# Pacing the GpSimd row gathers by the counting path's progress, a quarter of a unit at a time

A Trainium2 kernel in raw Bass, reviewed for correctness before it was run.

## The reference

~~~python
import numpy as np
import jax
import jax.numpy as jnp
def _softmax(x, axis=-1):
    return jax.nn.softmax(x, axis=axis)
def _gelu(x):
    return jax.nn.gelu(x, approximate=True)
def _silu(x):
    return jax.nn.silu(x)
def _sigmoid(x):
    return jax.nn.sigmoid(x)
def _layernorm(x, axis=-1, eps=1e-05):
    m = jnp.mean(x, axis=axis, keepdims=True)
    v = jnp.var(x, axis=axis, keepdims=True)
    return (x - m) / jnp.sqrt(v + eps)
def _scatter_add(tgt, idx, src, axis=0):
    return tgt.at[idx].add(src)
def _segment_sum(src, seg, n):
    return jax.ops.segment_sum(src, seg, n)
kernel_name = 'mk_gnn_resnorm_d1_gnn_r8_f7e9a5'
def setup_inputs(seed: int=0):
    np.random.seed(seed)
    _w = jnp.asarray
    def _rec_inputs():
        import jax
        import jax.numpy as jnp
        _gk = jax.random.key(seed)
        x = -0.000202 + 1 * jax.random.normal(jax.random.fold_in(_gk, 1), (12500, 64), jnp.float32)
        src = jax.random.randint(jax.random.fold_in(_gk, 2), (400000,), 0, 12500, jnp.int32)
        dst = jax.random.randint(jax.random.fold_in(_gk, 3), (400000,), 0, 12500, jnp.int32)
        _o = jnp.argsort(dst, stable=True)
        src = src[_o]
        dst = dst[_o]
        edge_attr_64 = -8.16379e-05 + 0.999858 * jax.random.normal(jax.random.fold_in(_gk, 12), (400000, 64), jnp.float32)
        edge_weight1 = jax.random.uniform(jax.random.fold_in(_gk, 13), (400000, 1), jnp.float32, 0.0, 0.999999)
        return (x, src, dst, edge_attr_64, edge_weight1)
    x, src, dst, edge_attr_64, edge_weight1 = _rec_inputs()
    def _L0_gnn_setup():
        import jax, jax.numpy as jnp
        import numpy as np
        N_SRC = 12500
        N_DST = 12500
        N_EDGES = 200000
        HID = 64
        key = jax.random.key(seed)
        ks = jax.random.split(key, 7)
        feat_src = jax.random.normal(ks[0], (N_SRC, HID), dtype=jnp.float32)
        review_feat = jax.random.normal(ks[1], (N_EDGES, HID), dtype=jnp.float32)
        edge_w = jax.random.uniform(ks[2], (N_EDGES, 1), dtype=jnp.float32)
        bound = float(np.sqrt(6.0 / (HID + HID)))
        node_w = jax.random.uniform(ks[3], (HID, HID), dtype=jnp.float32, minval=-bound, maxval=bound)
        review_w = jax.random.uniform(ks[4], (HID, HID), dtype=jnp.float32, minval=-bound, maxval=bound)
        src_idx = jax.random.randint(ks[5], (N_EDGES,), 0, N_SRC, dtype=jnp.int32)
        dst_idx = jax.random.randint(ks[6], (N_EDGES,), 0, N_DST, dtype=jnp.int32)
        return {'feat_src': feat_src, 'review_feat': review_feat, 'edge_w': edge_w, 'node_w': node_w, 'review_w': review_w, 'src_idx': src_idx, 'dst_idx': dst_idx}
    _L0_gnn_all = _L0_gnn_setup()
    _L0_gnn_in = {k: v for k, v in _L0_gnn_all.items() if k in ('node_w', 'review_w')}
    del _L0_gnn_all
    return {'x': x, 'src': src, 'dst': dst, 'edge_attr_64': edge_attr_64, 'edge_weight1': edge_weight1, 'L0_gnn_node_w': _L0_gnn_in['node_w'], 'L0_gnn_review_w': _L0_gnn_in['review_w']}
def reference(x, src, dst, edge_attr_64, edge_weight1, L0_gnn_node_w, L0_gnn_review_w):
    import jax
    import jax.numpy as jnp
    def _L0_gnn_ref(feat_src, review_feat, edge_w, node_w, review_w, src_idx, dst_idx):
        import jax, jax.numpy as jnp
        import numpy as np
        N_SRC = 12500
        N_DST = 12500
        N_EDGES = 200000
        HID = 64
        h = feat_src @ node_w.T
        rf = review_feat @ review_w.T
        m = (h[src_idx] + rf) * edge_w
        return jax.ops.segment_sum(m, dst_idx, num_segments=N_DST)
    x = _layernorm(x + _L0_gnn_ref(x, edge_attr_64, edge_weight1, L0_gnn_node_w, L0_gnn_review_w, src, dst), axis=-1)
    return x
_drawn_inputs = setup_inputs
def setup_inputs(seed=0):
    import zlib
    import numpy as np
    out = dict(_drawn_inputs(seed))
    spreads = {}
    factors = {}
    for name, (base, spread) in spreads.items():
        noise = np.random.default_rng([zlib.crc32(name.encode()), seed]).standard_normal(out[name].shape)
        drawn = base * np.exp(spread * noise) if base else spread * noise
        out[name] = jnp.asarray(drawn.astype(out[name].dtype))
    for name, factor in factors.items():
        out[name] = (out[name] * factor).astype(out[name].dtype)
    return out
~~~

## The kernel before

This version passed the check below.

Parts that the change does not touch are left out, as marked.

~~~python
from collections import namedtuple
from contextlib import ExitStack
import concourse.bass as bass
from concourse import mybir
ALU = mybir.AluOpType
ACT = mybir.ActivationFunctionType
F32 = mybir.dt.float32
F16 = mybir.dt.float16
BF16 = mybir.dt.bfloat16
I32 = mybir.dt.int32
U32 = mybir.dt.uint32
AX_X = mybir.AxisListType.X
P = 128
LO_BITS = 7
TILES = 25
CHUNK_SLOTS = 2
PARTS = 5
PART_BUFS = 3
WIN = 128
WIN_SHIFT = 7
GT = 18
HOT_BUFS = 3
SPAN = 7
UT = 16
SLOTS = 4
BATCH = 4
CYCLE = 16
UNITS = 116
STEPS = (2, 1, 2, 1, 2, 2, 1, 2, 1, 2)
LATE_UNITS = 4
PAD = 32
BEGUN = 2
FAR = -1000.0
LN_EPS = 1e-5
def build(nc, x, src, dst, attr, weight, node_w, review_w, out):
    NODES, F = x.shape
    EDGES = src.shape[0]
    CHUNK = P * TILES
    ALL_CHUNKS = EDGES // CHUNK
    GROUP = GT * P
    UNIT = UT * P
    COUNTED_FROM = UNITS * UNIT
    COUNTED = (EDGES - COUNTED_FROM) // P
    GROUPS = (COUNTED - 1) // GT + 1
    GT0 = COUNTED - (GROUPS - 1) * GT
    PER_PART = TILES // PARTS
    NS = GT * SPAN
    HI = (NODES - 1) // P + 1
    HALF = HI * SPAN // 2
    ROUND_GROUPS = len(STEPS)
    ROUNDS = (GROUPS - 1) // ROUND_GROUPS - 1
    BT = BATCH * UT
    BATCHES = UNITS // BATCH
    QUADS = P // PAD
    BLOCKS_U = UT // QUADS
    assert EDGES == ALL_CHUNKS * CHUNK and 2 * F == P
    assert sum(STEPS) == CYCLE and CYCLE == 4 * BATCH and SLOTS == BATCH and UNITS % BATCH == 0
    assert GROUPS - 1 == (ROUNDS + 1) * ROUND_GROUPS and UNITS == (ROUNDS + 1) * CYCLE + LATE_UNITS
    assert GT0 >= HOT_BUFS and GT % HOT_BUFS == 0 and UNITS <= P and GROUPS <= P
    assert TILES == PARTS * PER_PART and WIN == 1 << WIN_SHIFT and P == 1 << LO_BITS
    assert HI % 2 == 0 and HALF <= 512 and HI * SPAN <= 2048 and NS <= P and ALL_CHUNKS <= P
    MAX_WINDOWS = (NODES - 1) // WIN + 1
    ALL_WINDOWS = MAX_WINDOWS * ALL_CHUNKS
    late_rows = range(((UNITS - LATE_UNITS) * UNIT * NODES // EDGES - WIN) // P,
                      (UNITS * UNIT * NODES // EDGES + 2 * WIN) // P + 1)
    LATE_NODES = (late_rows[0] * P, (late_rows[-1] + 1) * P)
    J = 8
    middle = late_rows[len(late_rows) // 2]
    edges = sorted({*range(0, late_rows[0], J), late_rows[0], middle, *range(late_rows[-1] + 1, HI, J), HI})
    blocks = [(h, until - h) for h, until in zip(edges, edges[1:])]
    BLOCKS = len(blocks)
    late = [b for b, (h, _) in enumerate(blocks) if h in late_rows]
    early = [b for b in range(BLOCKS) if b not in late]
    ACT_BLOCKS = len(early) // 2 + 1
    assert late_rows[-1] + 1 < NODES // P and late_rows[0] > 0
    BY_P = NODES // P
    G_DST_DMAS = 1 + (GT - 1) // GT0 + 1
    with ExitStack() as ctx:
        def sb(name, shape, dt=F32):
            return ctx.enter_context(nc.sbuf_tensor(name, shape, dt))
        def ps(name, shape, dt=F32):
            return ctx.enter_context(nc.psum_tensor(name, shape, dt))
        def sem(name):
            return ctx.enter_context(nc.semaphore(name))
        sums = sb("sums", [P, NODES + WIN])
        rows = sb("rows", [P, SLOTS, UT, 2 * F])
        stage = [sb(f"stage{b}", [BT, 2, P], I32) for b in range(2)]
        stage_w = [sb(f"stage_w{b}", [BT, P]) for b in range(2)]
        unit_src = sb("unit_src", [BT, P])
        unit_rel = sb("unit_rel", [BT, P])
        unit_first = sb("unit_first", [BT, 1])
        first_at = sb("first_at", [BT, 2, BATCH * BLOCKS_U])
        first_mask = sb("first_mask", [BT, 2, BATCH * BLOCKS_U])
        quad_of = sb("quad_of", [BT, P])
        all_ones = sb("all_ones", [BT, P])
        part_i = sb("part_i", [P, 2], I32)
        part_f = sb("part_f", [P, 3])
        src_cols = sb("src_cols", [P, BATCH, BT], I32)
        rel_cols = sb("rel_cols", [P, BATCH, 2, BT])
        slot_dst = sb("slot_dst", [P, BATCH, BATCH * BLOCKS_U])
        unit_hot = [sb(f"unit_hot{b}", [P, UT, PAD]) for b in range(2)]
        slot_hot = [sb(f"slot_hot{b}", [P, BLOCKS_U, WIN]) for b in range(2)]
        unit_slots = [sb(f"unit_slots{b}", [P, BLOCKS_U * 2 * F]) for b in range(2)]
# ... lines 104 to 128 left out
        eps = sb("eps", [P, 1])
        group_tab = sb("group_tab", [1, GROUPS], I32)
        unit_tab = sb("unit_tab", [1, UNITS], I32)
        flag_tab = sb("flag_tab", [1, 2], I32)
        room = counts[:, :, :].rearrange("p h n -> p (h n)")
        def part(at, np_, shape, dt=F32):
# ... lines 135 to 138 left out
            flat = flat.bitcast(dt) if dt != F32 else flat
            return at + size, flat.rearrange("p (a b) -> p a b", a=shape[0])
        at, g_dst = part(0, GROUPS, [GT, P], I32)
        at, g_lo_hi = part(at, GROUPS, [2, GT])
        at, g_wide = part(at, GROUPS, [2, GT])
        at, g_bad = part(at, GROUPS, [1, 8])
        at, u_dst = part(at, UNITS, [UT, P], I32)
        at, u_lo_hi = part(at, UNITS, [2, UT])
        at, u_wide = part(at, UNITS, [2, UT])
        at, u_bad = part(at, UNITS, [1, 8])
        at, u_last = part(at, UNITS, [1, 1])
        at, slot_far = part(at, NS, [2, GT])
        at, bad_row = part(at, 1, [1, GROUPS + UNITS])
        at, u_rows = part(at, 1, [2, UNITS])
        at, g_worst = part(at, 1, [1, 2])
# ... lines 154 to 190 left out
        batch_ps = attr_ps[:, P:P + 3 * BT]
        first_ps = attr_ps[:, P + 3 * BT:P + 3 * BT + BATCH * BLOCKS_U]
        window_ps = unit_ps
        REL_COL = (W0 + 1) * GT
# ... lines 195 to 213 left out
        attr_landed = [sem(f"attr_landed{s}") for s in range(SLOTS)]
        gathers_begun = sem("gathers_begun")
        gathered = [sem(f"gathered{s}") for s in range(SLOTS)]
        unit_hot_made = sem("unit_hot_made")
# ... lines 218 to 230 left out
        scatter_ready = [sem(f"scatter_ready{q}") for q in range(PARTS)]
        part_used = [sem(f"part_used{q}") for q in range(PARTS - PART_BUFS)]
        window_summed = sem("window_summed")
        window_added = sem("window_added")
        left_ready = sem("left_ready")
        g_rows_landed = sem("g_rows_landed")
        g_attr_landed = sem("g_attr_landed")
        prepared = sem("prepared")
        prep_step = sem("prep_step")
        turned = sem("turned")
        cols_ready = sem("cols_ready")
        hot_rel_ready = sem("hot_rel_ready")
        hot_ready = sem("hot_ready")
        counted = sem("counted")
        counts_read = sem("counts_read")
        attr_read = sem("attr_read")
        x_summed = sem("x_summed")
        x_read = sem("x_read")
        slots_turned = sem("slots_turned")
        slots_read = sem("slots_read")
        slots_hot = sem("slots_hot")
        slots_multiplied = sem("slots_multiplied")
        sums_ready = sem("sums_ready")
        out_multiplied = sem("out_multiplied")
        out_added = sem("out_added")
        totals_ready = sem("totals_ready")
        centred = sem("centred")
        squared = sem("squared")
        var_ready = sem("var_ready")
        std_ready = sem("std_ready")
        rstd_ready = sem("rstd_ready")
        act_scaled = sem("act_scaled")
        pool_scaled = sem("pool_scaled")
        stored = sem("stored")
        block = ctx.enter_context(nc.Block())
        def by_partition(dram, c):
            return dram[bass.ds(c * CHUNK, CHUNK)].rearrange("(p k) -> p k", k=TILES)
        def tiles_of(g):
            return GT0 if isinstance(g, int) and g == 0 else GT
        def edges_of(g):
            if isinstance(g, int) and g == 0:
                return bass.ds(COUNTED_FROM, GT0 * P)
            return bass.ds(COUNTED_FROM + GT0 * P + (g - 1) * GROUP, GROUP)
        def tiles_before(g):
            return 0 if isinstance(g, int) and g == 0 else (g - 1) * GT + GT0
        weights = weight.rearrange("e a -> (e a)")
        def is_narrow(eng):
            return eng.value_load(flag_tab[0:1, 0:1], min_val=0, max_val=1)
        def is_calm(eng):
            return eng.value_load(flag_tab[0:1, 1:2], min_val=0, max_val=1)
        Unit = namedtuple("Unit", "u i b")
        Batch = namedtuple("Batch", "q buf stage k")
        Step = namedtuple("Step", "g units batch added")
        def unit_at(r, i):
            return Unit(r * CYCLE + i, i % CYCLE, r * BATCH + i // BATCH)
        def batch_at(r, c):
            return Batch(r * BATCH + c, c % BATCH, c % 2, r * (BATCH // 2) + c // 2)
        def round_steps(r):
            i, adds = 0, r * (CYCLE + ROUND_GROUPS) + 1
            for n, size in enumerate(STEPS):
                units = [unit_at(r, k) for k in range(i, i + size)]
                begun = [k // BATCH for k in range(i, i + size) if k % BATCH == 0]
                batch = batch_at(r, begun[0] + 2) if begun else None
                if isinstance(r, int) and batch and batch.q >= BATCHES:
                    batch = None
                yield Step(r * ROUND_GROUPS + n + 1, units, batch, adds)
                i += size
                adds += size + 1
        last_units = [unit_at(ROUNDS + 1, i) for i in range(LATE_UNITS)]
        last_adds = (ROUNDS + 1) * (CYCLE + ROUND_GROUPS) + 1
        def each_unit(eng, do):
            with eng.Fori(0, ROUNDS + 1) as r:
                for i in range(CYCLE):
                    do(unit_at(r, i))
            for unit in last_units:
                do(unit)
        def at_chunk_slot(c):
            return c, c % CHUNK_SLOTS, c // CHUNK_SLOTS
        def each_chunk(eng, do):
            with eng.Fori(0, ALL_CHUNKS // CHUNK_SLOTS) as r:
                for s in range(CHUNK_SLOTS):
                    do(r * CHUNK_SLOTS + s, s, r)
            assert ALL_CHUNKS % CHUNK_SLOTS == 1
            return do(*at_chunk_slot(ALL_CHUNKS - 1))
        @block.sync
        def _(sp):
            def load_batch(batch):
                if not isinstance(batch.q, int) or batch.q >= 2:
                    sp.wait_ge(batch_turned, batch.q - 1)
                edges = bass.ds(batch.q * (BT * P), BT * P)
                for n, dram in enumerate((src, dst)):
                    sp.dma_start(stage[batch.stage][:, n, :], dram[edges].rearrange("(t e) -> t e", e=P)
                                 ).then_inc(batch_landed[batch.stage], 16)
                sp.dma_start(stage_w[batch.stage][:, :], weights[edges].rearrange("(t e) -> t e", e=P)
                             ).then_inc(batch_landed[batch.stage], 16)
            def load_attr(unit):
                s = unit.i % SLOTS
                if not isinstance(unit.u, int) or unit.u >= SLOTS:
                    sp.wait_ge(unit_summed, unit.u - SLOTS + 1 + BEGUN)
                sp.dma_start(rows[:, s, :, F:2 * F],
                             attr[bass.ds(unit.u * UNIT, UNIT), :].rearrange("(t e) f -> e t f", e=P)
                             ).then_inc(attr_landed[s], 16)
            def load_unit(unit):
                if unit.i % BATCH == 0:
                    c = unit.i // BATCH
                    batch = Batch(unit.b + 1, (c + 1) % BATCH, (c + 1) % 2, None)
                    if not isinstance(unit.b, int) or 2 <= batch.q < BATCHES:
                        load_batch(batch)
                load_attr(unit)
            def load_chunk(c, s, r):
                sp.wait_ge(slot_free[s], r + 1)
                sp.dma_start(src_sb[:, s, :], by_partition(src, c)).then_inc(src_landed[s], 16)
                sp.dma_start(dst_sb[:, s, :], by_partition(dst, c)).then_inc(edge_landed[s], 16)
                sp.dma_start(w_sb[:, s, :], by_partition(weights, c)).then_inc(edge_landed[s], 16)
                sp.dma_start(chunk_rows[:, s, :, F:2 * F],
                             attr[bass.ds(c * CHUNK, CHUNK), :].rearrange("(p k) f -> p k f", k=TILES)
                             ).then_inc(edge_landed[s], 16)
            for c in range(2):
                load_batch(batch_at(0, c))
            sp.dma_start(u_dst, dst[0:COUNTED_FROM].rearrange("(u t e) -> u t e", t=UT, e=P)).then_inc(u_dst_loaded, 16)
            sp.dma_start(g_dst[1:GROUPS, :, :], dst[COUNTED_FROM + GT0 * P:EDGES].rearrange(
                "(g t e) -> g t e", t=GT, e=P)).then_inc(g_dst_loaded, 16)
            for t0 in range(0, GT, GT0):
                n = min(GT0, GT - t0)
                sp.dma_start(g_dst[0:1, t0:t0 + n, :], dst[COUNTED_FROM:COUNTED_FROM + n * P].rearrange(
                    "(a t e) -> a t e", a=1, e=P)).then_inc(g_dst_loaded, 16)
            sp.dma_start(w_both[:, 0:F], node_w).then_inc(w_loaded, 16)
            sp.dma_start(w_both[:, F:2 * F], review_w).then_inc(w_loaded, 16)
            for i in range(SLOTS):
                load_attr(unit_at(0, i))
            sp.wait_ge(tables_ready, 1)
            with sp.If(is_narrow(sp) == 1):
                for i in range(SLOTS, CYCLE):
                    load_unit(unit_at(0, i))
                with sp.Fori(1, ROUNDS + 1) as r:
                    for i in range(CYCLE):
                        load_unit(unit_at(r, i))
                for unit in last_units:
                    load_unit(unit)
            with sp.Else():
                for s in range(SLOTS):
                    sp.wait_ge(attr_landed[s], 16)
                    sp.wait_ge(gathered[s], 16 * UT)
                sp.dma_start(dst_i[:, 0, :], dst.rearrange("(c e) -> c e", e=CHUNK)).then_inc(chunk_dst_loaded, 16)
                each_chunk(sp, load_chunk)
            for n, b in enumerate(early + late):
                h0, j = blocks[b]
                if n < ACT_BLOCKS:
                    sp.wait_ge(act_scaled, n + 1)
                else:
                    sp.wait_ge(pool_scaled, n - ACT_BLOCKS + 1)
                whole = min(j, BY_P - h0)
                if whole:
                    sp.dma_start(out[h0 * P:(h0 + whole) * P, :].rearrange("(h l) f -> l h f", l=P),
                                 x_tab[:, h0:h0 + whole, :]).then_inc(stored, 16)
                if whole < j:
                    sp.dma_start(out[BY_P * P:NODES, :], x_tab[0:NODES - BY_P * P, BY_P, :]).then_inc(stored, 16)
            sp.wait_ge(stored, 16 * (sum(h0 < BY_P for h0, _ in blocks) + (BY_P < HI)))
        @block.gpsimd
        def _(pool):
            def gather_unit(unit):
                s, c = unit.i % SLOTS, unit.i // BATCH
                pool.wait_ge(src_ready, unit.b + 1)
                if not isinstance(unit.u, int) or unit.u >= SLOTS:
                    pool.wait_ge(unit_summed, unit.u - SLOTS + 1 + BEGUN)
                pool.sem_inc(gathers_begun, 1)
                for t in range(UT):
                    k = unit.i % BATCH * UT + t
                    pool.indirect_dma_start(
                        out=rows[:, s, t, 0:F], out_offset=None, in_=x,
                        in_offset=bass.IndirectOffsetOnAxis(ap=src_cols[:, c, k:k + 1].bitcast(U32), axis=0),
                    ).then_inc(gathered[s], 16)
            def gather_chunk(c, s, r):
                pool.wait_ge(src_landed[s], (r + 1) * 16)
                pool.wait_ge(slot_free[s], r + 1)
                pool.sem_inc(gathers_begun, 1)
                for k in range(TILES):
                    pool.indirect_dma_start(
                        out=chunk_rows[:, s, k, 0:F], out_offset=None, in_=x,
                        in_offset=bass.IndirectOffsetOnAxis(ap=src_sb[:, s, k:k + 1].bitcast(U32), axis=0),
                    ).then_inc(chunk_gathered[s][k // PER_PART], 16)
            pool.memset(ident[:, :], 0.0).then_inc(masks_made, 1)
            pool.memset(first_mask[:, 0, :], 1.0).then_inc(masks_made, 1)
            pool.memset(first_mask[:, 1, :], 0.0).then_inc(masks_made, 1)
            pool.iota(quad_of[:, :], pattern=[[1, QUADS], [0, PAD]], base=0, channel_multiplier=0,
                      allow_small_or_imprecise_dtypes=True).then_inc(masks_made, 1)
            pool.iota(part_i[:, 0:1], pattern=[[0, 1]], base=0, channel_multiplier=1).then_inc(masks_made, 1)
            pool.iota(column[:, :], pattern=[[1, WIN]], base=0, channel_multiplier=0,
                      allow_small_or_imprecise_dtypes=True).then_inc(masks_made, 1)
            pool.wait_ge(masks_made, 6)
            pool.affine_select(out=ident[:, :], in_=ident[:, :], compare_op=ALU.not_equal, fill=1.0,
                               base=0, pattern=[[-1, P]], channel_multiplier=1).then_inc(masks_made, 1)
            pool.affine_select(out=first_mask[:, 0, :], in_=first_mask[:, 0, :], compare_op=ALU.is_ge, fill=0.0,
                               base=0, pattern=[[-QUADS, BATCH * BLOCKS_U]], channel_multiplier=1
                               ).then_inc(masks_made, 1)
            pool.affine_select(out=first_mask[:, 1, :].rearrange("p (u b) -> p u b", u=BATCH),
                               in_=first_mask[:, 1, :].rearrange("p (u b) -> p u b", u=BATCH),
                               compare_op=ALU.not_equal, fill=-1.0,
                               base=0, pattern=[[-UT, BATCH], [0, BLOCKS_U]], channel_multiplier=1
                               ).then_inc(masks_made, 1)
            pool.wait_ge(masks_made, 9)
            pool.affine_select(out=first_mask[:, 0, :], in_=first_mask[:, 0, :], compare_op=ALU.is_ge, fill=0.0,
                               base=QUADS - 1, pattern=[[QUADS, BATCH * BLOCKS_U]], channel_multiplier=-1
                               ).then_inc(masks_made, 1)
            pool.memset(spread[:, :], 1.0).then_inc(pool_made, 1)
            pool.memset(fold[:, :], 0.0).then_inc(pool_made, 1)
            pool.iota(count16[:, :], pattern=[[1, HI * SPAN]], base=0, channel_multiplier=0,
                      allow_small_or_imprecise_dtypes=True).then_inc(pool_made, 1)
            pool.iota(slot_far[:, 0, :], pattern=[[-SPAN, GT]], base=0, channel_multiplier=1,
                      allow_small_or_imprecise_dtypes=True).then_inc(pool_made, 1)
            pool.wait_ge(pool_made, 4)
            pool.affine_select(out=fold[:, :], in_=fold[:, :], compare_op=ALU.not_equal, fill=1.0,
                               base=0, pattern=[[-1, F]], channel_multiplier=1).then_inc(pool_made, 1)
            pool.affine_select(out=spread[:, :], in_=spread[:, :], compare_op=ALU.is_ge, fill=0.0,
                               base=0, pattern=[[1, NS]], channel_multiplier=-SPAN).then_inc(pool_made, 1)
            pool.wait_ge(pool_made, 6)
            pool.affine_select(out=fold[:, :], in_=fold[:, :], compare_op=ALU.not_equal, fill=1.0,
                               base=-F, pattern=[[-1, F]], channel_multiplier=1).then_inc(pool_made, 1)
# ... lines 449 to 453 left out
            with pool.If(is_narrow(pool) == 1):
                for i in range(SLOTS, CYCLE):
                    gather_unit(unit_at(0, i))
                with pool.Fori(1, ROUNDS + 1) as r:
                    for i in range(CYCLE):
                        gather_unit(unit_at(r, i))
                for unit in last_units:
                    gather_unit(unit)
            with pool.Else():
                for s in range(SLOTS):
                    pool.wait_ge(attr_landed[s], 16)
                    pool.wait_ge(gathered[s], 16 * UT)
                each_chunk(pool, gather_chunk)
            for n, b in enumerate((early + late)[ACT_BLOCKS:]):
# ... lines 468 to 473 left out
        def _(dve):
# ... lines 475 to 480 left out
            def prepare_batch(batch):
                dve.wait_ge(batch_landed[batch.stage], (batch.k + 1) * 48)
                if not isinstance(batch.q, int) or batch.q >= 1:
                    dve.wait_ge(batch_turned, batch.q)
                src_i, dst_i = stage[batch.stage][:, 0, :], stage[batch.stage][:, 1, :]
# ... lines 486 to 494 left out
            def make_unit_hot(unit):
                h, k = unit.i % 2, unit.i % BATCH * UT
                dve.wait_ge(batch_read, unit.b + 1)
                dve.wait_ge(unit_summed, unit.u - 1 + BEGUN)
                hot = unit_hot[h][:, :, 0:SPAN]
                rel, w = (rel_cols[:, unit.i // BATCH, n, k:k + UT].unsqueeze(2).to_broadcast([P, UT, SPAN])
                          for n in range(2))
                dve.tensor_tensor(hot, column[:, 0:SPAN].unsqueeze(1).to_broadcast([P, UT, SPAN]), rel, ALU.is_equal
                                  ).then_inc(unit_hot_made, 1)
                dve.wait_ge(unit_hot_made, unit.u * 2 + 1)
                dve.tensor_tensor(hot, hot, w, ALU.mult).then_inc(unit_hot_made, 1)
            def make_slot_hot(unit):
                k = unit.i % BATCH * BLOCKS_U
                dve.wait_ge(batch_read, unit.b + 1)
                dve.wait_ge(unit_multiplied, unit.u - 1 + BEGUN)
                dve.tensor_tensor(slot_hot[unit.i % 2][:, :, :],
                                  column[:, :].unsqueeze(1).to_broadcast([P, BLOCKS_U, WIN]),
                                  slot_dst[:, unit.i // BATCH, k:k + BLOCKS_U].unsqueeze(2).to_broadcast(
                                      [P, BLOCKS_U, WIN]), ALU.is_equal).then_inc(slot_hot_made, 1)
            def copy_unit(unit):
# ... lines 515 to 522 left out
            def add_chunk(c, s, r, first=None):
# ... lines 524 to 531 left out
                with dve.Fori(first, until) as w:
# ... lines 533 to 546 left out
                    to = nc.s_assert_within(
                        base + (w - first) * WIN, 0, NODES - 1, skip_runtime_bounds_check_because=
                        "a chunk's last window begins at or before its largest dst, which is a node")
                    dve.tensor_tensor(sums[:, bass.ds(to, WIN)], sums[:, bass.ds(to, WIN)],
                                      window_ps[:, 0:WIN], ALU.add).then_inc(window_added, 1)
                dve.sem_inc(slot_free[s], 1)
                return until
            def make_chunk_tables():
                dve.wait_ge(chunk_dst_loaded, 16)
# ... lines 556 to 571 left out
                for s in range(CHUNK_SLOTS):
                    dve.sem_inc(slot_free[s], 1)
                dve.sem_inc(window_added, 1)
                dve.sem_inc(left_ready, 1)
                dve.sem_inc(chunk_tables, 1)
            def prepare(g):
                nt = tiles_of(g)
                dve.wait_ge(g_rows_landed, (g + 1) * 48)
                if not (isinstance(g, int) and g == 0):
                    dve.wait_ge(turned, g)
                src_i, dst_i, w_i = g_idx[0:nt, 0, :], g_idx[0:nt, 1, :], g_w[0:nt, :]
                cut, pack, parts = w_cut[0:nt, :, :], packed[0:nt, :, :], hi_lo[0:nt, :, :]
# ... lines 584 to 598 left out
            def make_hot(g, tiles):
                n0 = tiles_before(g)
                for t in tiles:
                    h = t % HOT_BUFS
                    if t >= HOT_BUFS:
                        dve.wait_ge(counted, n0 + t - HOT_BUFS + 1)
                    dve.tensor_scalar(hot_key[h][:, :], count16[:, :], cols[:, KEY, t:t + 1], None, ALU.is_equal)
                    made = dve.scalar_tensor_tensor(
# ... lines 607 to 609 left out
            def begin_hot(g):
                dve.wait_ge(cols_ready, g + 1)
                n0, nt = tiles_before(g), tiles_of(g)
                if not (isinstance(g, int) and g == 0):
                    dve.wait_ge(counted, n0)
                rel = hot_rel[:, 0:nt, :]
                dve.tensor_tensor(rel, column[:, 0:SPAN].unsqueeze(1).to_broadcast([P, nt, SPAN]),
# ... lines 617 to 663 left out
            def sums_are_ready(adds):
                dve.wait_ge(added, adds)
                dve.sem_inc(sums_ready, 1)
            dve.wait_ge(masks_made, 6)
            step(dve.tensor_scalar(part_i[:, 1:2], part_i[:, 0:1], QUADS - 1, None, ALU.bitwise_and))
# ... lines 669 to 721 left out
            dve.wait_ge(rows_turned, 1)
            at_ = GROUPS + UNITS
            dve.tensor_copy(bad_row[:, 0, :], row_ps[0:1, 0:at_])
            dve.tensor_copy(group_tab[:, :], row_ps[0:1, at_:at_ + GROUPS])
            dve.tensor_copy(u_rows, row_ps[0:1, at_ + GROUPS:at_ + GROUPS + 2 * UNITS].rearrange(
                "p (a u) -> p a u", a=2))
            step(dve.tensor_copy(unit_tab[:, :], row_ps[0:1, at_ + GROUPS:at_ + GROUPS + UNITS]))
            dst_of_late = u_rows[:, :, UNITS - LATE_UNITS:UNITS]
            dve.tensor_scalar(calm[:, 0, :], dst_of_late[:, 0, :], float(LATE_NODES[0]), None, ALU.is_ge)
# ... lines 731 to 745 left out
            with dve.If(narrow == 1):
# ... lines 747 to 753 left out
                def step_of(at, ahead):
# ... lines 755 to 772 left out
                    make_slots_hot(g)
                    if not (isinstance(g, int) and g == GROUPS - 1):
                        prepare(g + 1)
                        if at.batch:
# ... lines 777 to 785 left out
                total_nodes()
                add_slots(GROUPS - 1, last_adds)
                make_slot_hot(last_units[0])
                make_unit_hot(last_units[1])
                make_slot_hot(last_units[1])
                dve.wait_ge(x_summed, GROUPS)
                calm_now = is_calm(dve)
                with dve.If(calm_now == 1):
# ... lines 794 to 805 left out
                with dve.If(calm_now == 0):
                    dve.sem_inc(sums_ready, 1)
                    finish(early, 0)
            with dve.Else():
# ... lines 810 to 812 left out
                dve.wait_ge(window_added, until + 1)
                dve.sem_inc(sums_ready, 2)
                finish(early, 0)
            finish(late, len(early))
        @block.scalar
        def _(act):
# ... lines 819 to 834 left out
            def read_cols(g):
                act.wait_ge(turned, g + 1)
                if not isinstance(g, int) or g >= 1:
                    act.wait_ge(slots_hot, g)
                nt = tiles_of(g)
# ... lines 840 to 846 left out
            def read_counts(g, tiles):
                n0 = tiles_before(g)
                for t in tiles:
                    act.wait_ge(counted, n0 + t + 1)
                    if t == 0 and not (isinstance(g, int) and g == 0):
                        act.wait_ge(x_summed, g)
                    act.activation(
                        counts[:, :, t * SPAN:(t + 1) * SPAN].rearrange("p (a h) d -> p a h d", a=2),
# ... lines 855 to 864 left out
            def read_x_sums(g):
                act.wait_ge(x_summed, g + 1)
                ns = tiles_of(g) * SPAN
                act.activation(x_sums[:, 0:ns], x_sums_ps[:, 0:ns], ACT.Copy).then_inc(x_read, 1)
            act.sem_inc(unit_copied, BEGUN)
            load_rows(0)
            load_attr(0)
# ... lines 872 to 881 left out
            with act.If(is_narrow(act) == 1):
# ... lines 883 to 890 left out
                def step_of(at):
# ... lines 892 to 898 left out
                    read_attr(g)
                    if not (isinstance(g, int) and g == GROUPS - 1):
                        load_attr(g + 1)
                        if at.batch:
                            read_batch(at.batch)
                        read_cols(g + 1)
                        if not (isinstance(g, int) and g == GROUPS - 2):
                            load_rows(g + 2)
                    read_x_sums(g)
# ... lines 908 to 910 left out
                for at in round_steps(ROUNDS):
                    step_of(at)
                read_slots(GROUPS - 1)
            def square_and_root(n):
                h0, j = blocks[(early + late)[n]]
# ... lines 916 to 933 left out
        def _(pe):
            def turn_batch(batch):
                pe.wait_ge(batch_prepared, batch.q + 1)
                if not isinstance(batch.q, int) or batch.q >= 1:
                    pe.wait_ge(batch_read, batch.q)
                    pe.wait_ge(src_ready, batch.q)
# ... lines 940 to 944 left out
            def sum_unit(unit):
                s, h = unit.i % SLOTS, unit.i % 2
                pe.wait_ge(unit_hot_made, unit.u * 2 + 2)
                pe.wait_ge(attr_landed[s], (unit.b + 1) * 16)
                pe.wait_ge(gathered[s], (unit.b + 1) * (16 * UT))
                pe.wait_ge(unit_copied, unit.u + BEGUN)
                for b in range(BLOCKS_U):
# ... lines 952 to 964 left out
            def sum_chunk(c, s, r, first=None):
# ... lines 966 to 968 left out
                with pe.Fori(first, until) as w:
                    pe.wait_ge(edge_landed[s], (r + 1) * 48)
                    pe.wait_ge(window_added, w + 1)
                    for k in range(TILES):
# ... lines 973 to 976 left out
                        done = pe.matmul(window_ps[:, 0:WIN], chunk_rows[:, s, k, :],
                                         scatter[:, q % PART_BUFS, i * WIN:(i + 1) * WIN],
                                         start=(k == 0), stop=(k == TILES - 1))
                        if i == PER_PART - 1 and q < PARTS - PART_BUFS:
                            done.then_inc(part_used[q], 1)
                    done.then_inc(window_summed, 1)
                return until
            def turn_cols(g):
                pe.wait_ge(prepared, g + 1)
                if not isinstance(g, int) or g >= 1:
                    pe.wait_ge(cols_ready, g)
                nt = tiles_of(g)
                pe.matmul(turn_ps[0:nt * SPAN, REL_COL:REL_COL + 1], spread[0:nt, 0:nt * SPAN], tile_first[0:nt, 0:1],
                          start=True, stop=True)
                for q in range(W0):
                    pe.transpose(turn_ps[:, q * GT:q * GT + nt], packed[0:nt, q, :], ident[0:nt, 0:nt])
                pe.transpose(turn_ps[:, W0 * GT:W0 * GT + nt], g_w[0:nt, :], ident[0:nt, 0:nt]).then_inc(turned, 1)
            def count_tiles(g, tiles):
                n0 = tiles_before(g)
                for t in tiles:
                    h, b = t % HOT_BUFS, t % 2
                    pe.wait_ge(hot_ready, n0 + t + 1)
                    if t % 2 == 0:
                        until = min(t + 2, tiles_of(g))
                        pe.matmul(attr_ps[0:(until - t) * F, t * SPAN:until * SPAN],
                                  g_attr[:, t:until, :].rearrange("p t f -> p (t f)"),
                                  hot_rel[:, t:until, :].rearrange("p t d -> p (t d)"), start=True, stop=True)
                    if not (isinstance(g, int) and n0 + t < 2):
                        pe.wait_ge(counts_read, n0 + t - 1)
                    for i in range(3):
                        for a in range(2):
                            last = pe.matmul(count_ps[b][:, a, 0:HALF], hot_lo[h][:, i, :],
                                             hot_key[h][:, a * HALF:(a + 1) * HALF], start=(i == 0), stop=(i == 2))
                    last.then_inc(counted, 1)
            def wait_attr(g):
                pe.wait_ge(g_attr_landed, (g + 1) * 16)
                if not isinstance(g, int) or g >= 1:
                    pe.wait_ge(attr_read, g)
            def sum_x(g, batch=None):
                ns = tiles_of(g) * SPAN
                pe.wait_ge(counts_read, tiles_before(g) + tiles_of(g))
                if not isinstance(g, int) or g >= 1:
                    pe.wait_ge(slots_read, g)
                for hi in range(HI):
                    if hi == HI // 2:
                        if batch:
                            pe.wait_ge(attr_read, g + 1)
                            turn_batch(batch)
                        if not (isinstance(g, int) and g == GROUPS - 1):
                            turn_cols(g + 1)
                    half = hi % 2
                    done = pe.matmul(x_sums_ps[half * F:(half + 1) * F, 0:ns], x_tab[:, hi, :], counts[:, hi, 0:ns],
                                     start=(hi < 2), stop=(hi >= HI - 2))
                done.then_inc(x_summed, 1)
            def turn_slots(g):
                pe.wait_ge(x_read, g + 1)
# ... lines 1033 to 1042 left out
            def multiply_out(which, before, ready):
                pe.wait_ge(sums_ready, ready)
                for n, b in enumerate(which, before):
# ... lines 1046 to 1051 left out
                    last.then_inc(out_multiplied, 1)
            pe.sem_inc(unit_summed, BEGUN)
            pe.sem_inc(unit_multiplied, BEGUN)
            pe.wait_ge(masks_made, 10)
            turn_batch(batch_at(0, 0))
# ... lines 1057 to 1059 left out
            at_ = 0
            for col, n in ((g_bad[:, 0, 7:8], GROUPS), (u_bad[:, 0, 7:8], UNITS), (g_lo_hi[:, 0, 0:1], GROUPS),
                           (u_lo_hi[:, 0, 0:1], UNITS), (u_last[:, 0, :], UNITS)):
                turned_row = pe.matmul(row_ps[0:1, at_:at_ + n], col, ident[0:n, 0:n], start=True, stop=True)
# ... lines 1064 to 1069 left out
            with pe.If(is_narrow(pe) == 1):
# ... lines 1071 to 1098 left out
                run_steps(ROUNDS)
                turn_slots(GROUPS - 1)
                multiply_slots(GROUPS - 1, last_adds)
                calm_now = is_calm(pe)
                with pe.If(calm_now == 1):
# ... lines 1104 to 1124 left out
INPUTS = ["x", "src", "dst", "edge_attr_64", "edge_weight1", "L0_gnn_node_w", "L0_gnn_review_w"]
def kernel(**inputs):
# ... lines 1127 to 1131 left out
    for name in INPUTS:
        a = np.ascontiguousarray(inputs[name])
        arrays[name] = a
        args.append(nc.dram_tensor(name, a.shape, mybir.dt.from_np(a.dtype), kind="ExternalInput").ap())
    out = nc.dram_tensor("out", arrays["x"].shape, F32, kind="ExternalOutput").ap()
    build(nc, *args, out)
    result = run_bass_kernel_spmd(nc, [arrays], core_ids=[0])
    return result.results[0]["out"]
~~~

## The change

The indirect gathers of `x` rows used to be issued as soon as a slot of `rows` was free, so sixteen came in a burst. The change splits each unit's sixteen gathers into four quarters. Each quarter is held until the TensorE counting path has reached a matching point, about two units (`LEAD = 8` quarters) ahead of average consumption. `wait_progress` turns a quarter's place in the round into a wait on `x_summed`, `counted` or `turned`, using measured fractions of a step (`AT_FIRST`, `AT_TILE`), so the gathers spread evenly beside the other DMA traffic.

~~~diff
--- before.py
+++ after.py
@@ -27,8 +27,12 @@
 CYCLE = 16
 UNITS = 116
 STEPS = (2, 1, 2, 1, 2, 2, 1, 2, 1, 2)
 LATE_UNITS = 4
+QUARTERS = 4
+LEAD = 8
+AT_FIRST = 0.09
+AT_TILE = 0.034
 PAD = 32
 BEGUN = 2
 FAR = -1000.0
 LN_EPS = 1e-5
@@ -277,13 +281,13 @@
         def is_narrow(eng):
             return eng.value_load(flag_tab[0:1, 0:1], min_val=0, max_val=1)
         def is_calm(eng):
             return eng.value_load(flag_tab[0:1, 1:2], min_val=0, max_val=1)
-        Unit = namedtuple("Unit", "u i b")
+        Unit = namedtuple("Unit", "u i b r")
         Batch = namedtuple("Batch", "q buf stage k")
         Step = namedtuple("Step", "g units batch added")
         def unit_at(r, i):
-            return Unit(r * CYCLE + i, i % CYCLE, r * BATCH + i // BATCH)
+            return Unit(r * CYCLE + i, i % CYCLE, r * BATCH + i // BATCH, r)
         def batch_at(r, c):
             return Batch(r * BATCH + c, c % BATCH, c % 2, r * (BATCH // 2) + c // 2)
         def round_steps(r):
             i, adds = 0, r * (CYCLE + ROUND_GROUPS) + 1
@@ -387,15 +391,29 @@
                     sp.dma_start(out[BY_P * P:NODES, :], x_tab[0:NODES - BY_P * P, BY_P, :]).then_inc(stored, 16)
             sp.wait_ge(stored, 16 * (sum(h0 < BY_P for h0, _ in blocks) + (BY_P < HI)))
         @block.gpsimd
         def _(pool):
+            def wait_progress(unit, quarter):
+                steps_ahead, at = divmod(((unit.i * QUARTERS + quarter - LEAD) * ROUND_GROUPS) / (CYCLE * QUARTERS), 1)
+                g = unit.r * ROUND_GROUPS + int(steps_ahead) + 1
+                if isinstance(g, int) and (g < 1 or g >= GROUPS):
+                    return
+                t = int((at - AT_FIRST) / AT_TILE)
+                if at < AT_FIRST:
+                    pool.wait_ge(x_summed, g)
+                elif t < GT:
+                    pool.wait_ge(counted, tiles_before(g) + t + 1)
+                elif not isinstance(g, int) or g + 1 < GROUPS:
+                    pool.wait_ge(turned, g + 2)
             def gather_unit(unit):
                 s, c = unit.i % SLOTS, unit.i // BATCH
                 pool.wait_ge(src_ready, unit.b + 1)
                 if not isinstance(unit.u, int) or unit.u >= SLOTS:
                     pool.wait_ge(unit_summed, unit.u - SLOTS + 1 + BEGUN)
-                pool.sem_inc(gathers_begun, 1)
                 for t in range(UT):
+                    if t % (UT // QUARTERS) == 0:
+                        wait_progress(unit, t // (UT // QUARTERS))
+                        pool.sem_inc(gathers_begun, 1)
                     k = unit.i % BATCH * UT + t
                     pool.indirect_dma_start(
                         out=rows[:, s, t, 0:F], out_offset=None, in_=x,
                         in_offset=bass.IndirectOffsetOnAxis(ap=src_cols[:, c, k:k + 1].bitcast(U32), axis=0),
~~~

## The check

The check is the build for the chip, then a run in the instruction-level simulator with its race detector on. The run must end, and the outputs must be finite and agree with the reference within bounds. The ways it can end:

A. it passes
B. a data race: two accesses to the same memory (SBUF, PSUM or DRAM) that nothing orders, a PSUM bank conflict among them
C. a semaphore race: a wait that different increments can meet, or an increment or clear that is not ordered with a wait and can change what the wait sees
D. deadlock or hang: instructions wait on each other for ever, whether the build finds the cycle, the simulator stops, or the run times out
E. NaN or inf turns up in an output or on the way
F. wrong values: finite, but they differ from the reference by more than the check allows
G. a read of memory that was never written or still holds another tile's data, or an access out of bounds
H. the build refuses the kernel: no space, an operand or instruction that the hardware rules do not allow, or a check of the builder such as low-precision accumulation
I. the chip stops the program with an error

## The review, before the run

**Cycle between gathers and TensorE (largest risk).** Pool now waits on PE events, and `sum_unit` on PE waits on `gathered[s]`. With the given sizes, COUNTED = 1269, GROUPS = 71, GT0 = 9 and ROUNDS = 6.

A quarter's position is (4i + q − 8)·10/64 steps. For the last quarter of units 0..15 the step index is −1,−1,0,1,1,2,2,3,4,4,5,6,6,7,7,8. `STEPS` consumes those units in steps 0,0,1,2,2,3,4,4,5,5,6,7,7,8,9,9. Every gate therefore lies in an earlier step than its consumer.

The tightest gates are units 1, 4, 9 and 12, at about 0.72 to 0.84 of the preceding step. There they wait on `turned >= g + 2`. `turn_cols(g + 1)` meets this inside `sum_x(g)`, still in that preceding step. An event of step m needs only units of steps up to m. `make_unit_hot` runs ahead but waits only for unit u−2. Induction over steps closes the cycle, assuming the omitted PE step sums its own `units`.

**Reachability of each target.**
- `x_summed >= g` needs `sum_x(g-1)`.
- `counted >= tiles_before(g) + t + 1` has t < 18 and g ≥ 1, so group 0's nine tiles never matter.
- For r = 0, units 0 and 1 give g < 1 and return.
- For the last units, r = 7. The highest targets are `turned >= 71` (71 increments in total), `x_summed >= 70` (71 in total) and `counted >= 1251 + 18 = 1269` (exactly the total). The next quarter has g + 1 = 71 and waits for nothing.

**First four units.** SP's Else waits `gathered[s]` for all four slots, so units 0..3 are evidently gathered before Pool's If. Unit 2 now waits `x_summed >= 1` there. Unit 3 goes as far as `counted >= 28`, the first tile of group 2.

On the narrow path the other engines enter their own branches independently. They need only units 0 and 1 for step g = 1 and unit 2 for g = 2, so Pool is released.

On the wide path nothing visible raises `x_summed`. Pool would stay before its If, and SP would wait for `gathered[2]` for ever. This is the place that deserves the least trust.

Whether the checked input takes that path: sorted random `dst` has about 32 edges per node. A 128-edge tile exceeds `SPAN = 7` only if six whole nodes hold at most 126 edges against a mean of 192, about 4.7 sigma. Over 3125 tiles that is improbable, so the run should be narrow.

**gathers_begun.** It rises four times per unit instead of once. No visible line waits on it. A hidden waiter would be released earlier, never later, and units 0 and 1 alone give eight increments. The total of 464 is small beside `gathered`, which reaches 7424.

**Races.** The slot guard `unit_summed >= u - SLOTS + 1 + BEGUN` still precedes the first gather of a unit. Later quarters follow on the same queue. `gathered[s]` still receives 16·UT per unit. `src_cols` has four buffers. Batch q+4 is turned while batch q+2 is starting, after batch q's units were summed and so after their gathers completed. Late gathers do not weaken that.

**Semaphore use.** `counted`, `x_summed` and `turned` are raised by PE alone, in program order. Pool is one more monotone waiter.

**Build.** `unit.i` is always a Python int, so `divmod` yields plain numbers. `unit.r` alone may be a register. Inside the loop r ≥ 1, so g ≥ 9. Net negative constants already occur in `unit.u - SLOTS + 1 + BEGUN`. The extra field of `Unit` is harmless where access is by name.

**Numerics and shapes.** No operand, index or output changes.

Chances: A 86%, B 2%, C 2%, D 7%, E 0.5%, F 0.5%, G 0.5%, H 1%, I 0.5%.

Forecast: A

## The result

The version passed the check. It also gave the right result on a Trainium2 chip.

## An earlier try

An earlier version of this change deadlocked:

~~~text
DeadlockException: Deadlock detected!
simulate(): machine quiescent with 6 timeline(s) still parked — deadlock:
  core 0 I-16690: parked on SemWait { wait: SyncWait { sync_type: semaphore, id: 126, ant_name: Some("gathered1"), wait_mode: sem_ge_imm, wait_value: Some(7424), wait_reg: None }, receive_overhead_ns: 12 }
  core 0 I-2584: parked on SemWait { wait: SyncWait { sync_type: semaphore, id: 169, ant_name: Some("turned"), wait_mode: sem_ge_imm, wait_value: Some(72), wait_reg: None }, receive_overhead_ns: 8 }
  core 0 I-405: parked on SemWait { wait: SyncWait { sync_type: semaphore, id: 192, ant_name: Some("pool_scaled"), wait_mode: sem_ge_imm, wait_value: Some(1), wait_reg: None }, receive_overhead_ns: 0 }
  core 0 I-6726: parked on SemWait { wait: SyncWait { sync_type: semaphore, id: 131, ant_name: Some("unit_summed"), wait_mode: sem_ge_imm, wait_value: Some(116), wait_reg: None }, receive_overhead_ns: 7 }
  core 0 I-6728: parked on DeviceAcquire { device: Engine { engine: DVE, component: WAIT_STAGE }, role: OTHER, parts: DeviceParts { mask: 65535, mode: 0 } }
[cut]
~~~

From that version to this one:

~~~diff
--- before.py
+++ after.py
@@ -396,19 +396,19 @@
                 steps_ahead, at = divmod(((unit.i * QUARTERS + quarter - LEAD) * ROUND_GROUPS) / (CYCLE * QUARTERS), 1)
                 g = unit.r * ROUND_GROUPS + int(steps_ahead) + 1
                 if isinstance(g, int) and (g < 1 or g >= GROUPS):
                     return
                 t = int((at - AT_FIRST) / AT_TILE)
                 if at < AT_FIRST:
                     pool.wait_ge(x_summed, g)
                 elif t < GT:
                     pool.wait_ge(counted, tiles_before(g) + t + 1)
-                else:
+                elif not isinstance(g, int) or g + 1 < GROUPS:
                     pool.wait_ge(turned, g + 2)
             def gather_unit(unit):
                 s, c = unit.i % SLOTS, unit.i // BATCH
                 pool.wait_ge(src_ready, unit.b + 1)
                 if not isinstance(unit.u, int) or unit.u >= SLOTS:
                     pool.wait_ge(unit_summed, unit.u - SLOTS + 1 + BEGUN)
                 for t in range(UT):
                     if t % (UT // QUARTERS) == 0:
                         wait_progress(unit, t // (UT // QUARTERS))
~~~

## Which parts matter

Each of these was run through the same check:

- the change without its part at lines 396 to 398 (from `pool.sem_inc(gathers_begun, 1)`) of the kernel before: passed the check

## Why

**The gates can all be met on the checked path.** `COUNTED` is 1269, so `GROUPS` is 71 and `GT0` is 9. PE raises `turned` once per `turn_cols`, 71 times in all. It raises `counted` 1269 times and `x_summed` 71 times.

The last units have r = 7. Here is what their quarters wait for:

- Unit 112: `turned` 71 twice, `x_summed` 70, then `counted` 1255.
- Unit 113: `counted` 1260, 1264 and 1269.
- Unit 113's last quarter: position −1/64·10, so g = 70, `at` = 0.84 and t = 22. It falls into the final branch.

That branch now reads `elif not isinstance(g, int) or g + 1 < GROUPS:`, and 71 < 71 is false, so nothing is waited for. Units 114 and 115 give g = 71, or 72 in the last quarter of unit 115, and return.

**The earlier try decides this point.** With a bare `else`, that same quarter waited for `turned` 72. Only `wait_progress` can ask for 72: `read_cols` asks for at most 71 and `prepare` for at most 70.

In Pool's order the wait stands before the last four gathers of unit 113. In PE's order the last `turn_cols` stands in `sum_x(69)`, because `sum_x(70)` skips it under `g == GROUPS - 1`. No increment is left to come.

The other semaphore waits shown follow from it (the message is cut before the sixth timeline):

- `gathered1` at 7424 is 29 × 256, which is `sum_unit` of unit 113.
- `unit_summed` at 116 is DVE's `copy_unit` of unit 113, which needs unit 113 summed.
- `pool_scaled` is raised after Pool's gathers.

So this was a wait for an increment that does not exist, not a cycle.

**No cycle between the gathers and PE.** With `LEAD = 8`, each unit's last gate lies in an earlier step than the one whose `units` list holds it. The closest are units 1 and 9 (0.84 of the step before) and units 4 and 12 (0.72). They wait for `turn_cols(g + 1)`, which PE issues inside `sum_x(g)` of that preceding step.

With `LEAD = 0`, unit 1's last quarter would wait for a tile of the second step while `STEPS` places unit 1 in the first. If the omitted PE step sums its own `units`, as the review assumed, PE and Pool would then block each other; not run.

**`t < GT` keeps `counted` in its group.** Without it, unit 113's last quarter would ask for 1251 + 23 = 1274, above 1269; not run.

**Reuse of `rows` is unchanged.** `pool.wait_ge(unit_summed, unit.u - SLOTS + 1 + BEGUN)` still precedes a unit's first gather. PE still waits for the full `(unit.b + 1) * (16 * UT)`. A gate within a unit holds gathers back and moves none ahead of that wait.

**The run with a part left out.** The part of the change at lines 396 to 398 holds the only call of `wait_progress`. Without them the old burst remains, beside unused definitions and a wider `Unit`. Its pass shows that the rest is harmless and says nothing about the gates.

**Not settled.** Units 2 and 3 appear to be gathered before the branch, now behind gates that run from `x_summed` 1 through `turned` 3 to `counted` 28. Whether anything raises these on the wide path is not visible. The earlier try's `gathered1` target belongs to the narrow path, and no run shows the wide one. What waits on `gathers_begun` is not visible either.

## On a chip

This version also gave the right result on a Trainium2 chip, and its gates are semaphore counts rather than times, so by the code a different speed of the gathers moves the waits but does not remove an ordering. The wide path on a chip, and whether the pacing gains any time there, rest on nothing shown.

## The review in hindsight

The forecast was right. The deciding step was comparing the highest target of each gate with the total of its semaphore: `turned >= 71` against 71, `counted >= 1269` against 1269, and "The next quarter has g + 1 = 71 and waits for nothing." That is the very quarter on which the earlier try hung.

The second useful step was listing the gate step and the consuming step of all sixteen units, which shows every gate at least one step early.

The doubt about the wide path was fair and stays open. The argument that the input is narrow was statistical; the earlier try's wait on `gathered1` at 7424 later agreed with it.

One argument was loose. For `gathers_begun` it said a hidden waiter "would be released earlier, never later". That answers a hang but not an ordering, since an early release can itself be a fault. This version passed the check, and by its place before the gathers the increment marks a beginning, not landed data.

## What to carry to other kernels

When a change makes one engine wait on another's progress, compute the largest target of each new wait and compare it with the total number of increments on each path that reaches the wait, above all in the peeled last trips. A "next group" target needs its own guard where no next group exists, as the hang on `turned` 72 shows. Then list, for each item, the step that releases it and the step that consumes it, and check that release comes first in the other engine's code order.
